# A change to a kernel

A Trainium2 kernel in raw Bass. Each change is traced through the code before it is run; then its result is given, and at the end why.

## The inputs

From the reference program:

~~~python
kernel_name = 'mk_adj_ffn_d1_adj_r2_3ab2ab'
~~~

The reference program's inputs, by name, type and shape:

~~~text
x: float32 [1354, 256]
adj: float32 [1354, 1354]
L0_gnn_weight: float32 [256, 256]
L0_gnn_bias: float32 [256]
L0_ffn_router_w: float32 [256, 8]
L0_ffn_router_b: float32 [8]
L0_ffn_w1: float32 [8, 256, 512]
L0_ffn_b1: float32 [8, 512]
L0_ffn_wg: float32 [8, 512, 512]
L0_ffn_bg: float32 [8, 512]
L0_ffn_wv: float32 [8, 512, 512]
L0_ffn_bv: float32 [8, 512]
L0_ffn_w2: float32 [8, 512, 256]
L0_ffn_b2: float32 [8, 256]
~~~

## The kernel

This version passes the check below. Parts that the changes do not touch are left out, as marked.

~~~python
from contextlib import ExitStack
import concourse.bass as bass
from concourse import mybir
F32 = mybir.dt.float32
F16 = mybir.dt.float16
I32 = mybir.dt.int32
U32 = mybir.dt.uint32
ALU = mybir.AluOpType
ACT = mybir.ActivationFunctionType
AX = mybir.AxisListType.X
EPS = 1e-5
P = 128
S_ADJ = 1024.0
S_W = 64.0
S_X = 2.0
def gnn_moe(nc, x, adj, gnn_w, gnn_b, router_w, router_b, w1, b1, wg, bg, wv, bv, w2, b2, out, rows_dram):
    N, D = x.shape
    E, _, H = w1.shape
    NT = -(-N // P)
    KD, KH = D // P, H // P
    ROW = D + E
    MAXT = (2 * N + E * P) // P
    LIN = MAXT + NT + 3
    C_W1, C_WG, C_WV, C_W2 = 0, KD * H, KD * H + KH * H, KD * H + 2 * KH * H
    C_END = C_W2 + KH * D
    HALF = C_WV
    PIECE = 1024
    assert C_END == 2 * HALF and HALF % PIECE == 0
    PIECES = C_END // PIECE
    CONV0 = 3
    SH = S_X * S_W
    SV = SH * S_W
    H_SB = 4.0 * S_X * S_W
    D_SC = S_ADJ ** -0.5
    OUT_STORES = 16 * NT
    X_PARTS = [(0, 4), (4, N // P)]
    def rows(t):
        return min(P, N - t * P)
    ctx = ExitStack()
    with ctx:
        def sb(name, shape, dt=F32):
            return ctx.enter_context(nc.sbuf_tensor(name, shape, dt))
        def sem(name):
            return ctx.enter_context(nc.semaphore(name))
        bank = [ctx.enter_context(nc.psum_tensor(f"bank{i}", [P, 512], F32)) for i in range(8)]
        ident = sb("ident", [P, P])
        before = sb("before", [P, P], F16)
        ones = sb("ones", [P, P], F16)
# ... lines 49 to 52 left out
        spare = sb("spare", [P, 1])
# ... lines 54 to 94 left out
        seen = sb("seen", [P, NT + 1, E], F16)
# ... lines 96 to 107 left out
        tiles = sb("tiles", [1, E])
        tiles_below = sb("tiles_below", [1, E, E])
        first = sb("first", [1, E])
        skip = sb("skip", [1, E - 1])
        passed = xn1[0:1].rearrange("p s d -> p (s d)")[:, 0:LIN * (E - 1)].rearrange("p (t e) -> p t e", e=E - 1)
        column = sb("column", [1, LIN])
        table = sb("table", [1, 3 * E + 1], I32)
        columns = sb("columns", [1, LIN], I32)
        grid = sb("grid", [P, E * NT])
        is_pad = sb("is_pad", [P, E * NT])
        src = sb("src", [P, E * NT], U32)
        dst = sb("dst", [P, E * NT], U32)
        dst_of = sb("dst_of", [P, LIN], U32)
        w_hi = sb("w_hi", [P, 2, C_END], F16)
        w_lo = sb("w_lo", [P, 2, C_END], F16)
        src_i = sb("src_i", [P, 1], U32)
        dst_i = sb("dst_i", [P, 1], U32)
        gates = sb("gates", [P, LIN, E])
# ... lines 126 to 128 left out
        def view(n, dt=F16):
            w = n * (2 if dt == F32 else 1)
            v = arena[:, used[0]:used[0] + w]
            used[0] += w
            return v.bitcast(F32) if dt == F32 else v
# ... lines 134 to 137 left out
        silu = view(KH * P, F32).rearrange("p (k n) -> p k n", k=KH)
        gated = view(KH * P, F32).rearrange("p (k n) -> p k n", k=KH)
        y_sb = view(D, F32)
        xg = view(ROW, F32)
        gT_hi = view(KH * P).rearrange("p (k n) -> p k n", k=KH)
        gT_lo = view(KH * P).rearrange("p (k n) -> p k n", k=KH)
        x_in = [sem(f"x_in{n}") for n in range(3)]
# ... lines 145 to 150 left out
        consts = sem("consts")
# ... lines 152 to 182 left out
        mask_ready = sem("mask_ready")
        gate_ready = sem("gate_ready")
        rank_psum = sem("rank_psum")
        at_ready = sem("at_ready")
        list_psum = sem("list_psum")
        count_psum = sem("count_psum")
        table_ready = sem("table_ready")
        src_ready = sem("src_ready")
        dst_ready = sem("dst_ready")
        w_zero = sem("w_zero")
        chain = sem("chain")
        w_hi_ready = sem("w_hi_ready")
        w_ready = sem("w_ready")
        first_copied = sem("first_copied")
        src_copied = sem("src_copied")
        dst_kept = sem("dst_kept")
        dst_copied = sem("dst_copied")
        gathered = sem("gathered")
        xg_free = sem("xg_free")
        xT_psum = sem("xT_psum")
        xhi_ready = sem("xhi_ready")
        x_ready = sem("x_ready")
# ... lines 205 to 211 left out
        gated_ready = sem("gated_ready")
# ... lines 213 to 217 left out
        def expert_columns(buf, slot):
            v = buf[:, slot]
            return (v[:, C_W1:C_WG].rearrange("p (k n) -> p k n", k=KD), v[:, C_WG:C_WV].rearrange("p (k n) -> p k n", k=KH),
                    v[:, C_WV:C_W2].rearrange("p (k n) -> p k n", k=KH), v[:, C_W2:C_END].rearrange("p (k n) -> p k n", k=KH))
        def table_at(eng, column, least, most):
            return eng.value_load(table[0:1, bass.ds(column, 1)], min_val=least, max_val=most)
        def expert_pair(eng, pair):
            first_tile = table_at(eng, 2 * pair, 0, MAXT)
            n = [table_at(eng, 2 * pair + (E + slot), 1, NT) for slot in range(2)]
            split_by = [table_at(eng, 2 * pair + (2 * E + slot), 0, MAXT + 2) for slot in range(2)]
            second_tile = nc.s_assert_within(first_tile + n[0], 1, MAXT,
                                             skip_runtime_bounds_check_because="all tiles together are MAXT at most")
            return [(0, 2 * pair, (2 * pair + (E - 1)) % E, first_tile, n[0], split_by[0]),
                    (1, 2 * pair + 1, 2 * pair, second_tile, n[1], split_by[1])]
        @block.sync
        def _(sp):
            for j in range(NT):
                r = rows(j)
                if j >= 4:
                    sp.wait_ge(adj_ready, j - 3)
                sp.dma_start(adj_stage[j % 4][0:r, :], adj[j * P:j * P + r, :]).then_inc(adj_in[j % 4], 16)
            def load_weights(e, g):
                if g == 0:
                    parts = ((w1, C_W1, C_WG), (wg, C_WG, C_WV))
                else:
                    parts = ((wv, C_WV, C_W2), (w2, C_W2, C_END))
                for src, a, b in parts:
                    v = src[bass.ds(e, 1)].rearrange("e (k p) n -> p (e k) n", p=P)
                    sp.dma_start(stage[:, a:b].rearrange("p (k n) -> p k n", k=v.shape[1]), v).then_inc(stage_in[g], 16)
            sp.wait_ge(adj_ready, NT)
            for g in range(2):
                load_weights(0, g)
            for t in range(NT):
                r = rows(t)
                sp.wait_ge(x1_ready, t + 1)
                sp.dma_start(out[t * P:t * P + r, :], x_sb[0:r, t, :]).then_inc(out_written, 16)
                sp.wait_ge(gate_ready, t + 1)
                sp.dma_start(rows_dram[t * P:t * P + r, :], row[0:r, t % 4, :]).then_inc(row_out[t % 4], 16)
            with sp.Fori(1, E) as e:
                for g in range(2):
                    sp.wait_ge(w_ready, 2 * e + (g - 1))
                    load_weights(e, g)
        @block.gpsimd
        def _(pool):
            pool.memset(ident[:], 0.0).then_inc(consts, 1)
            pool.memset(ones[:], 1.0).then_inc(consts, 1)
            pool.memset(eps[:], EPS).then_inc(consts, 1)
            pool.memset(minus_half[:], -0.5).then_inc(consts, 1)
            pool.iota(iota_p[:], [[1, P]], base=0, channel_multiplier=0, allow_small_or_imprecise_dtypes=True).then_inc(consts, 1)
            pool.iota(iota_s[:], [[1, E * NT]], base=0, channel_multiplier=0, allow_small_or_imprecise_dtypes=True).then_inc(consts, 1)
            pool.iota(iota_e[:], [[0, 2], [1, E]], base=0, channel_multiplier=0, allow_small_or_imprecise_dtypes=True).then_inc(consts, 1)
            pool.iota(token1[:], [[P, NT]], base=1, channel_multiplier=1, allow_small_or_imprecise_dtypes=True).then_inc(consts, 1)
            pool.iota(spare[:], [[1, 1]], base=N + 1, channel_multiplier=1, allow_small_or_imprecise_dtypes=True).then_inc(consts, 1)
            pool.memset(below[:], 1.0).then_inc(consts, 1)
            pool.iota(tile_no[:], [[1, LIN]], base=0, channel_multiplier=0, allow_small_or_imprecise_dtypes=True).then_inc(consts, 1)
            pool.wait_ge(consts, 11)
            pool.affine_select(out=ident[:], in_=ident[:], compare_op=ALU.not_equal, fill=1.0, base=0,
                               pattern=[[-1, P]], channel_multiplier=1).then_inc(consts, 1)
            pool.affine_select(out=before[:], in_=ones[:], compare_op=ALU.is_gt, fill=0.0, base=0,
                               pattern=[[1, P]], channel_multiplier=-1).then_inc(consts, 1)
            pool.affine_select(out=below[:], in_=below[:], compare_op=ALU.is_gt, fill=0.0, base=0,
                               pattern=[[1, E], [-1, E]], channel_multiplier=0).then_inc(consts, 1)
            pool.wait_ge(mv_ready, 1)
            pool.tensor_tensor(rstd1[:], mv[:, :, 1], eps[:], ALU.add).then_inc(eps_added, 1)
            pool.wait_ge(eps_added, 1)
            pool.tensor_tensor(rstd1[:], rstd1[:], minus_half[:], ALU.pow).then_inc(rstd1_ready, 1)
            pool.wait_ge(small_in, SMALL)
            for t in range(NT):
                r = rows(t)
                pool.wait_ge(xn1_ready, t + 1)
                pool.tensor_tensor(x_sb[0:r, t, :], x_sb[0:r, t, :], gnn_b_sb[0:r, :], ALU.add).then_inc(xb_ready, 1)
            for w in (w_hi, w_lo):
                pool.memset(w[:, 1, C_W2:C_END].bitcast(F32), 0.0).then_inc(w_zero, 1)
            pool.memset(gates[:, 0, :], 0.0).then_inc(w_zero, 1)
            pool.iota(dst_of[:, 0:1], [[1, 1]], base=N, channel_multiplier=1).then_inc(w_zero, 1)
# ... lines 293 to 307 left out
                                                 w_hi[:, 0, b:b + PIECE // 2], ALU.subtract)
                    if (a + PIECE) % HALF == 0:
                        ins.then_inc(w_ready, 1)
            def gather(c, copied, kept, tile, count):
                pool.tensor_copy(src_i[:], src[:, bass.ds(c, 1)]).then_inc(copied, 1)
                pool.tensor_copy(dst_of[:, bass.ds(tile + 1, 1)], dst[:, bass.ds(c, 1)]).then_inc(kept, 1)
                pool.wait_ge(table_ready, 1)
                pool.wait_ge(copied, count)
                pool.indirect_dma_start(out=xg, out_offset=None, in_=rows_dram,
                                        in_offset=bass.IndirectOffsetOnAxis(ap=src_i[:, 0:1], axis=0)).then_inc(gathered, 16)
            def add_rows(tile1):
                pool.wait_ge(y_ready, tile1 + 1)
                pool.wait_ge(dst_kept, tile1 + 1)
                pool.wait_ge(summed, 16 * tile1 + 16)
                pool.tensor_copy(dst_i[:], dst_of[:, bass.ds(tile1, 1)]).then_inc(dst_copied, 1)
                pool.wait_ge(table_ready, 1)
                pool.wait_ge(dst_copied, tile1 + 1)
                pool.indirect_dma_start(out=out, out_offset=bass.IndirectOffsetOnAxis(ap=dst_i[:, 0:1], axis=0),
                                        in_=y_out[:], in_offset=None, compute_op=ALU.add).then_inc(summed, 16)
            pool.wait_ge(table_ready, 2)
            total = table_at(pool, 3 * E, E, MAXT)
            c0 = pool.value_load(columns[0:1, 0:1], min_val=0, max_val=E * NT - 1)
            pool.wait_ge(src_ready, 1)
            pool.wait_ge(dst_ready, 1)
            pool.wait_ge(w_zero, 4)
            for s in range(4):
                pool.wait_ge(row_out[s], 16 * len(range(s, NT, 4)))
            gather(c0, first_copied, dst_kept, 0, 1)
            pool.wait_ge(out_written, OUT_STORES)
            with pool.Fori(0, total) as i:
                c = pool.value_load(columns[0:1, bass.ds(i + 1, 1)], min_val=0, max_val=E * NT - 1)
                pool.wait_ge(xg_free, i + 1)
                gather(c, src_copied, dst_kept, i + 1, i + 1)
                add_rows(i)
            add_rows(total)
            pool.wait_ge(summed, 16 * total + 32)
            pool.wait_ge(gathered, 16 * total + 16)
        @block.scalar
        def _(act):
            full = (N // P) * P
# ... lines 348 to 355 left out
                act.dma_start(bias_rows[n * E * KH:(n + 1) * E * KH, :], b.rearrange("e (k p) -> (e k) p", p=P)).then_inc(small_in, 16)
            act.dma_start(b2_sb[:], b2.rearrange("e d -> (e d)").partition_broadcast(P).rearrange("p (e d) -> p e d", e=E)).then_inc(small_in, 16)
            act.wait_ge(small_in, SMALL)
            act.wait_ge(consts, 14)
            act.activation(gnn_w_hi[:], gnn_w_sb[:], ACT.Copy, scale=S_W).then_inc(gnn_w_scaled, 1)
            def adj_hi(j):
                r = rows(j)
                act.wait_ge(adj_in[j % 4], 16 * (j // 4 + 1))
                act.activation(adj_split[0:r, 0, j, :], adj_stage[j % 4][0:r, :], ACT.Copy, scale=S_ADJ).then_inc(adj_hi_ready, 1)
            def h_copy(t):
                r = rows(t)
                act.wait_ge(h_psum, t + 1)
                act.activation(h_sb[0:r, t, :], bank[t % 2][0:r, 0:D], ACT.Copy, scale=H_SB / SH).then_inc(h_ready, 1)
# ... lines 369 to 384 left out
            def weights_hi(slot, g, piece):
                a = g * HALF + piece * PIECE
                return act.activation(w_hi[:, slot, a:a + PIECE], stage[:, a:a + PIECE], ACT.Copy, scale=S_W)
            def xT2_copy(t):
                r, s = rows(t), t % 2
                act.wait_ge(xT2_psum, t + 1)
                act.activation(xnT2[:, s, :, 0:r], bank[2][:, 0:KD * P].rearrange("p (k n) -> p k n", k=KD)[:, :, 0:r],
                               ACT.Copy).then_inc(xT2_ready, 1)
            def exps(t):
                r, s = rows(t), t % 2
                act.wait_ge(negm_ready, t + 1)
                act.activation(ex[0:r, s, :], sc[0:r, s, :], ACT.Exp, bias=neg_m[0:r, s:s + 1],
                               accum_out=esum[0:r, s:s + 1]).then_inc(exp_ready, 1)
# ... lines 398 to 409 left out
            def x_hi(i):
                act.wait_ge(xT_psum, i + 1)
                act.activation(xT_hi, bank[7][:, 0:KD * P].rearrange("p (k n) -> p k n", k=KD), ACT.Copy,
                               scale=S_X).then_inc(xhi_ready, 1)
            def weights_hi_group(e, slot, g):
                act.wait_ge(stage_in[g], 32 * e + 64)
                for piece in range(HALF // PIECE):
                    weights_hi(slot, g, piece).then_inc(w_hi_ready, 1)
            def scaled_y(i, e):
                act.wait_ge(table_ready, 1)
                act.wait_ge(y_sb_ready, i + 1)
                act.wait_ge(summed, 16 * i + 16)
                act.activation(y_out[:], y_sb, ACT.Copy, scale=gates[:, bass.ds(i, 1), bass.ds(e, 1)]).then_inc(y_ready, 1)
            def hidden(i, slot):
                for half in range(2):
                    act.wait_ge(hid_psum, 2 * i + (half + 1))
                    for m in (2 * half, 2 * half + 1):
                        ins = act.activation(hT_hi[:, m, :], bank[half][:, (m % 2) * P:(m % 2 + 1) * P], ACT.Identity,
                                             bias=bias_of[:, slot, 0, m:m + 1])
                    ins.then_inc(hid_hi, 1)
                x_hi(i + 1)
            def gated_units(i, slot):
                for f in range(KH + 1):
                    if f < KH:
                        act.wait_ge(gv_psum, KH * i + (f + 1))
                        act.activation(silu[:, f, :], bank[2 + f][:, 0:P], ACT.Silu, scale=1.0 / SV,
                                       bias=bias_of[:, slot, 1, f:f + 1]).then_inc(silu_ready, 1)
                    if f >= 1:
                        act.wait_ge(gated_f32, KH * i + f)
                        act.activation(gT_hi[:, f - 1, :], gated[:, f - 1, :], ACT.Copy,
                                       scale=1.0 / SV).then_inc(gated_hi, 1)
# ... lines 441 to 459 left out
                        with act.If(split_by > 0):
                            weights_hi_group(e, 1 - slot, 1)
                        act.nop()
            scaled_y(table_at(act, 3 * E, E, MAXT), E - 1)
        @block.vector
        def _(dve):
            links = [0]
            def mark(ins):
                links[0] += 1
                ins.then_inc(chain, 1)
                return links[0]
            def after(marked):
                dve.wait_ge(chain, marked)
            dve.memset(y_out[:], 0.0).then_inc(zero_ready, 1)
# ... lines 474 to 492 left out
            def xT1_lo(t):
                r = rows(t)
                dve.wait_ge(xT1_hi, t + 1)
                dve.scalar_tensor_tensor(out=xnT1[:, 1, :, t * P:t * P + r],
                                         in0=bank[2 + t % 2][:, 0:KD * P].rearrange("p (k n) -> p k n", k=KD)[:, :, 0:r],
                                         scalar=S_X, in1=xnT1[:, 0, :, t * P:t * P + r],
                                         op0=ALU.mult, op1=ALU.subtract).then_inc(xT1_ready, 1)
# ... lines 500 to 530 left out
            def weights_lo(slot, g, piece):
                a = g * HALF + piece * PIECE
                return dve.scalar_tensor_tensor(out=w_lo[:, slot, a:a + PIECE], in0=stage[:, a:a + PIECE], scalar=S_W,
                                                in1=w_hi[:, slot, a:a + PIECE], op0=ALU.mult, op1=ALU.subtract)
            def residual(t):
                r, s = rows(t), t % 2
                dve.wait_ge(agg_psum, t + 1)
                dve.wait_ge(xb_ready, t + 1)
                dve.scalar_tensor_tensor(out=x_sb[0:r, t, :], in0=bank[s][0:r, 0:D], scalar=dinv_out[0:r, t:t + 1],
                                         in1=x_sb[0:r, t, :], op0=ALU.mult, op1=ALU.add).then_inc(x1_ready, 1)
            def normalise(t):
                r, s = rows(t), t % 2
                dve.wait_ge(rstd2_ready, t + 1)
                if t >= 4:
                    dve.wait_ge(row_out[t % 4], 16 * (t // 4))
                dve.tensor_scalar(row[0:r, t % 4, 0:D], x_sb[0:r, t, :], mv2[0:r, s, 0:1], rstd2[0:r, s:s + 1],
                                  ALU.subtract, ALU.mult).then_inc(xn2_ready, 1)
            def token_tiles(n, c, p):
# ... lines 549 to 602 left out
                if p >= 0:
                    dve.tensor_scalar(at_p[0:rp, sp_, 1, :], iota_p[0:rp, :], slot_p[0:rp, 1:2], None, ALU.is_equal)
                    for k in range(2):
                        ins = dve.tensor_scalar(at_c[0:rp, sp_, k, :], iota_s[0:rp, :], slot_c[0:rp, k:k + 1],
                                                token1[0:rp, p:p + 1], ALU.is_equal, ALU.mult)
                    ins.then_inc(at_ready, 1)
                if c >= 0:
                    after(c6)
                    dve.scalar_tensor_tensor(out=row[0:rc, c % 4, D:ROW], in0=ex[0:rc, sc_, :], scalar=erec[0:rc, sc_:sc_ + 1],
                                             in1=mask[0:rc, c, :], op0=ALU.mult, op1=ALU.mult).then_inc(gate_ready, 1)
            dve.wait_ge(small_in, SMALL)
            dve.wait_ge(consts, 14)
            for t in range(NT):
                token_tiles(t, t - 2, t - 3)
                normalise(t)
            token_tiles(None, NT - 2, NT - 3)
            token_tiles(None, NT - 1, NT - 2)
            dve.wait_ge(count_psum, 1)
            a1 = mark(dve.tensor_scalar(cnt_i[:], bank[4][0:1, 0:E], float(P - 1), None, ALU.add))
            after(a1)
            a1 = mark(dve.tensor_scalar(cnt_q[:], cnt_i[:], 7, None, ALU.logical_shift_right))
            after(a1)
            a1 = mark(dve.tensor_scalar(tiles[:], cnt_q[:], 1.0, None, ALU.max))
            after(a1)
            a1 = mark(dve.tensor_tensor(tiles_below[:], below[:], tiles[:].unsqueeze(1).to_broadcast([1, E, E]), ALU.mult))
            dve.tensor_copy(table[:, E:2 * E], tiles[:])
            dve.tensor_scalar(skip[:], tiles[:, 0:E - 1], -1.0, float(NT), ALU.mult, ALU.add)
            dve.memset(table[:, 3 * E - 1:3 * E], 0)
            after(a1)
            a1 = mark(dve.tensor_reduce(first[:], tiles_below[:], AX, ALU.add))
            after(a1)
            dve.tensor_copy(table[:, 0:E], first[:])
            dve.tensor_scalar(table[:, 2 * E:3 * E - 1], first[:, 0:E - 1], 2.0, None, ALU.add)
            dve.tensor_tensor(table[:, 3 * E:3 * E + 1], first[:, E - 1:E], tiles[:, E - 1:E], ALU.add).then_inc(table_ready, 1)
            a1 = mark(dve.tensor_tensor(passed, tile_no[:].unsqueeze(2).to_broadcast([1, LIN, E - 1]),
                                        first[:, 1:E].unsqueeze(1).to_broadcast([1, LIN, E - 1]), ALU.is_ge))
            after(a1)
            a1 = mark(dve.tensor_tensor(passed, passed, skip[:].unsqueeze(1).to_broadcast([1, LIN, E - 1]), ALU.mult))
            after(a1)
            a1 = mark(dve.tensor_reduce(column[:], passed, AX, ALU.add))
            after(a1)
            a1 = mark(dve.tensor_tensor(column[:], column[:], tile_no[:], ALU.add))
            after(a1)
            dve.tensor_scalar(columns[:], column[:], float(E * NT - 1), None, ALU.min).then_inc(table_ready, 1)
            token_tiles(None, -1, NT - 1)
            dve.wait_ge(list_psum, NT)
            a1 = mark(dve.tensor_copy(grid[:], bank[5][:, 0:E * NT]))
            for f in range(KH):
                dve.memset(gT_hi[:, f, :], 0.0)
                dve.memset(gT_lo[:, f, :], 0.0).then_inc(gated_ready, 1)
            after(a1)
            dve.tensor_scalar(src[:], grid[:], -1.0, 0.0, ALU.add, ALU.max).then_inc(src_ready, 1)
            a1 = mark(dve.tensor_scalar(is_pad[:], grid[:], 0.0, spare[:, 0:1], ALU.is_equal, ALU.mult))
            after(a1)
            dve.scalar_tensor_tensor(out=dst[:], in0=grid[:], scalar=-1.0, in1=is_pad[:], op0=ALU.add, op1=ALU.add).then_inc(dst_ready, 1)
            def x_lo(i):
                dve.wait_ge(xhi_ready, i + 1)
                dve.scalar_tensor_tensor(out=xT_lo, in0=bank[7][:, 0:KD * P].rearrange("p (k n) -> p k n", k=KD), scalar=S_X,
                                         in1=xT_hi, op0=ALU.mult, op1=ALU.subtract).then_inc(x_ready, 1)
                dve.tensor_copy(gates[:, bass.ds(i + 1, 1), :], xg[:, D:ROW].unsqueeze(1)).then_inc(xg_free, 1)
            def weights_lo_group(e, slot, g):
                n = HALF // PIECE
                if g == 0:
                    after_e = nc.s_assert_within(e + 1, 1, E - 1, skip_runtime_bounds_check_because="it runs where an expert follows")
                    dve.tensor_copy(bias_of[:, slot], biases[:, :, bass.ds(after_e, 1), :].rearrange("p b e k -> p b (e k)"))
                for piece in range(n):
                    dve.wait_ge(w_hi_ready, 2 * n * e + (2 * n + g * n + piece + 1))
                    ins = weights_lo(slot, g, piece)
                ins.then_inc(w_ready, 1)
            def finish_y(i, e):
                dve.wait_ge(y_psum, i + 1)
                dve.scalar_tensor_tensor(out=y_sb, in0=bank[6][:, 0:D], scalar=1.0 / S_W,
                                         in1=b2_sb[:, bass.ds(e, 1), :].rearrange("p e d -> p (e d)"),
                                         op0=ALU.mult, op1=ALU.add).then_inc(y_sb_ready, 1)
            def hidden(i, slot, e_before):
                for half in range(2):
                    dve.wait_ge(hid_hi, 2 * i + (half + 1))
                    for m in (2 * half, 2 * half + 1):
                        ins = dve.scalar_tensor_tensor(out=hT_lo[:, m, :], in0=bank[half][:, (m % 2) * P:(m % 2 + 1) * P],
                                                       scalar=bias_of[:, slot, 0, m:m + 1], in1=hT_hi[:, m, :],
                                                       op0=ALU.add, op1=ALU.subtract)
                    ins.then_inc(hid_ready, 1)
                x_lo(i + 1)
                finish_y(i, e_before)
            def gated_units(i, slot):
                for f in range(KH + 1):
                    if f < KH:
                        dve.wait_ge(silu_ready, KH * i + (f + 1))
                        dve.scalar_tensor_tensor(out=gated[:, f, :], in0=bank[2 + f][:, P:2 * P], scalar=bias_of[:, slot, 2, f:f + 1],
                                                 in1=silu[:, f, :], op0=ALU.add, op1=ALU.mult).then_inc(gated_f32, 1)
                    if f >= 1:
                        dve.wait_ge(gated_hi, KH * i + f)
                        dve.scalar_tensor_tensor(out=gT_lo[:, f - 1, :], in0=gated[:, f - 1, :], scalar=1.0 / SV,
                                                 in1=gT_hi[:, f - 1, :], op0=ALU.mult, op1=ALU.subtract).then_inc(gated_ready, 1)
            dve.wait_ge(gathered, 16)
            x_lo(0)
            with dve.Fori(0, E // 2) as pair:
                for slot, e, e_before, t0, n, split_by in expert_pair(dve, pair):
# ... lines 701 to 712 left out
                        with dve.If(split_by > 0):
                            weights_lo_group(e, 1 - slot, 1)
                        dve.nop()
            finish_y(table_at(dve, 3 * E, E, MAXT), E - 1)
        @block.tensor
        def _(pe):
            def three(o, a_hi, a_lo, b_hi, b_lo, start, stop):
                pe.matmul(o, a_hi, b_hi, start=start, stop=False, skip_group_check=True)
                pe.matmul(o, a_hi, b_lo, start=False, stop=False, skip_group_check=True)
                return pe.matmul(o, a_lo, b_hi, start=False, stop=stop, skip_group_check=True)
            pe.wait_ge(consts, 14)
            pe.wait_ge(small_in, SMALL)
            nb = 3 * E * KH
            pe.transpose(bank[7][:, 0:nb], bias_rows[:, :], ident[0:nb, 0:nb]).then_inc(bias_T, 1)
            def xT1(t):
                r = rows(t)
                pe.wait_ge(xn1_ready, t + 1)
                if t >= 2:
                    pe.wait_ge(xT1_ready, t - 1)
                for k in range(KD):
                    ins = pe.transpose(bank[2 + t % 2][:, k * P:k * P + r], xn1[0:r, t % 2, k * P:(k + 1) * P], ident[0:r, 0:r])
                ins.then_inc(xT1_psum, 1)
            def h_rows(t):
                r = rows(t)
                pe.wait_ge(xT1_ready, t + 1)
                if t == 0:
                    pe.wait_ge(dve_consts, 1)
                if t >= 2:
                    pe.wait_ge(h_ready, t - 1)
                for k in range(KD):
                    ins = three(bank[t % 2][0:r, 0:D], xnT1[:, 0, k, t * P:t * P + r], xnT1[:, 1, k, t * P:t * P + r],
                                gnn_w_hi[:, k, :], gnn_w_lo[:, k, :], k == 0, k == KD - 1)
                ins.then_inc(h_psum, 1)
            def degrees(j):
                rj = rows(j)
                pe.wait_ge(adj_ready, j + 1)
                for t in range(NT):
                    r = rows(t)
                    for part in range(2):
                        ins = pe.matmul(bank[6][0:r, t:t + 1], adj_split[0:rj, part, j, t * P:t * P + r], ones[0:rj, 0:1],
                                        start=(j == 0 and t == 0 and part == 0), stop=(j == NT - 1 and part == 1), skip_group_check=True)
                return ins
# ... lines 755 to 774 left out
            def xT2(t):
                r, s = rows(t), t % 2
                pe.wait_ge(xn2_ready, t + 1)
                if t >= 1:
                    pe.wait_ge(xT2_ready, t)
                for k in range(KD):
                    ins = pe.transpose(bank[2][:, k * P:k * P + r], row[0:r, t % 4, k * P:(k + 1) * P], ident[0:r, 0:r])
                ins.then_inc(xT2_psum, 1)
            def score(t):
                r, s = rows(t), t % 2
                pe.wait_ge(xT2_ready, t + 1)
                if t >= 1:
                    pe.wait_ge(negm_ready, t)
                for k in range(KD):
                    ins = pe.matmul(bank[3][0:r, 0:E], xnT2[:, s, k, 0:r], router_w_sb[:, k, :], start=(k == 0), stop=(k == KD - 1))
                ins.then_inc(score_psum, 1)
            def ranks(t):
                r = rows(t)
                pe.wait_ge(mask_ready, t + 1)
                if 1 <= t < NT - 1:
                    pe.wait_ge(at_ready, t)
                pe.matmul(bank[4][0:r, 0:E], before[0:r, 0:r], mask[0:r, t, :], start=True, stop=False)
                pe.matmul(bank[4][0:r, 0:E], ones[:, 0:r], seen[:, t, :], start=False, stop=True).then_inc(rank_psum, 1)
            def listing(t):
                r, s = rows(t), t % 2
                pe.wait_ge(at_ready, t + 1)
                for k in range(2):
                    ins = pe.matmul(bank[5][:, 0:E * NT], at_p[0:r, s, k, :], at_c[0:r, s, k, :],
                                    start=(t == 0 and k == 0), stop=(t == NT - 1 and k == 1), skip_group_check=True)
                ins.then_inc(list_psum, 1)
            for t in range(NT + 2):
                if t < NT:
# ... lines 807 to 819 left out
            score(NT - 1)
            ranks(NT - 2)
            listing(NT - 3)
            pe.wait_ge(mask_ready, NT)
            pe.wait_ge(at_ready, NT - 1)
            pe.matmul(bank[4][:, 0:E], ones[:, :], seen[:, NT, :], start=True, stop=True).then_inc(count_psum, 1)
            pe.wait_ge(table_ready, 1)
            ranks(NT - 1)
            listing(NT - 2)
            listing(NT - 1)
            def xT(i):
                pe.wait_ge(gathered, 16 * i + 16)
                for k in range(KD):
                    ins = pe.transpose(bank[7][:, k * P:(k + 1) * P], xg[:, k * P:(k + 1) * P], ident[:, :])
                ins.then_inc(xT_psum, 1)
            pe.wait_ge(bias_ready, 1)
            pe.wait_ge(w_zero, 4)
            xT(0)
            def output_layer(i, slot):
                w2_h, w2_l = expert_columns(w_hi, slot)[3], expert_columns(w_lo, slot)[3]
                for f in range(KH):
                    pe.wait_ge(gated_ready, KH * i + (f + 1))
                    ins = three(bank[6][:, 0:D], gT_hi[:, f, :], gT_lo[:, f, :], w2_h[:, f, :], w2_l[:, f, :],
                                f == 0, f == KH - 1)
                ins.then_inc(y_psum, 1)
            def expert_tile(i, e, slot, slot_before):
                w1_h, wg_h, wv_h, _ = expert_columns(w_hi, slot)
                w1_l, wg_l, wv_l, _ = expert_columns(w_lo, slot)
                pe.wait_ge(w_ready, 2 * e + 2)
                pe.wait_ge(x_ready, i + 1)
                for half in range(2):
                    for m in (2 * half, 2 * half + 1):
                        for k in range(KD):
                            c = slice(m * P, (m + 1) * P)
                            ins = three(bank[half][:, (m % 2) * P:(m % 2 + 1) * P], w1_h[:, k, c], w1_l[:, k, c],
                                        xT_hi[:, k, :], xT_lo[:, k, :], m % 2 == 0 and k == 0, k == KD - 1)
                    ins.then_inc(hid_psum, 1)
                xT(i + 1)
                output_layer(i, slot_before)
                def gate_value(f, k):
                    c = slice(f * P, (f + 1) * P)
                    three(bank[2 + f][:, 0:P], wg_h[:, k, c], wg_l[:, k, c], hT_hi[:, k, :], hT_lo[:, k, :], k == 0, k == KH - 1)
                    return three(bank[2 + f][:, P:2 * P], wv_h[:, k, c], wv_l[:, k, c], hT_hi[:, k, :], hT_lo[:, k, :],
                                 False, k == KH - 1)
                pe.wait_ge(hid_ready, 2 * i + 1)
                for k in range(2):
                    for f in range(KH):
                        gate_value(f, k)
                pe.wait_ge(hid_ready, 2 * i + 2)
                for f in range(KH):
                    for k in range(2, KH):
                        ins = gate_value(f, k)
                    ins.then_inc(gv_psum, 1)
# ... lines 873 to 876 left out
                        with pe.Fori(t0 + 1, t0 + n) as i:
                            expert_tile(i, e, slot, slot)
                        pe.nop()
            output_layer(table_at(pe, 3 * E, E, MAXT), (E - 1) % 2)
SMALL = 16 * 8
_INS = ["x", "adj", "L0_gnn_weight", "L0_gnn_bias", "L0_ffn_router_w", "L0_ffn_router_b", "L0_ffn_w1", "L0_ffn_b1",
        "L0_ffn_wg", "L0_ffn_bg", "L0_ffn_wv", "L0_ffn_bv", "L0_ffn_w2", "L0_ffn_b2"]
def kernel(**inputs):
# ... lines 885 to 890 left out
    for name in _INS:
        a = _np.ascontiguousarray(inputs[name])
        arrays[f"in_{name}"] = a
        args.append(nc.dram_tensor(f"in_{name}", a.shape, _mybir.dt.from_np(a.dtype), kind="ExternalInput").ap())
    n, d = inputs["x"].shape
    e = inputs["L0_ffn_b1"].shape[0]
    args.append(nc.dram_tensor("out", (n + P, d), _mybir.dt.float32, kind="ExternalOutput").ap())
    args.append(nc.dram_tensor("rows", (n, d + e), _mybir.dt.float32, kind="Internal").ap())
# ... lines 899 to 902 left out
~~~

## The check

Each version is built for the chip and then run in the instruction-level simulator with its race detector on. The run must end, and the outputs must be finite and agree with the reference within bounds. A version can fail by a data race, a semaphore race, a deadlock, NaN or inf, wrong values, a read of memory that it has not written, or a refusal by the build. The simulator fills memory that was never written with NaN and refuses most reads of bytes that still belong to an earlier tile.

## Change 1, to the kernel above

~~~diff
--- before.py
+++ after.py
@@ -111,7 +111,9 @@
         skip = sb("skip", [1, E - 1])
         passed = xn1[0:1].rearrange("p s d -> p (s d)")[:, 0:LIN * (E - 1)].rearrange("p (t e) -> p t e", e=E - 1)
         column = sb("column", [1, LIN])
-        table = sb("table", [1, 3 * E + 1], I32)
+        follows = sb("follows", [1, E // 2])
+        parts = sb("parts", [1, E // 2])
+        table = sb("table", [1, E // 2 + 1], I32)
         columns = sb("columns", [1, LIN], I32)
         grid = sb("grid", [P, E * NT])
         is_pad = sb("is_pad", [P, E * NT])
@@ -138,6 +140,7 @@
         silu = view(KH * P, F32).rearrange("p (k n) -> p k n", k=KH)
         gated = view(KH * P, F32).rearrange("p (k n) -> p k n", k=KH)
         y_sb = view(D, F32)
+        landing = view(ROW, F32)
         xg = view(ROW, F32)
         gT_hi = view(KH * P).rearrange("p (k n) -> p k n", k=KH)
         gT_lo = view(KH * P).rearrange("p (k n) -> p k n", k=KH)
@@ -198,7 +201,7 @@
         dst_kept = sem("dst_kept")
         dst_copied = sem("dst_copied")
         gathered = sem("gathered")
-        xg_free = sem("xg_free")
+        xg_ready = sem("xg_ready")
         xT_psum = sem("xT_psum")
         xhi_ready = sem("xhi_ready")
         x_ready = sem("x_ready")
@@ -219,16 +222,18 @@
             v = buf[:, slot]
             return (v[:, C_W1:C_WG].rearrange("p (k n) -> p k n", k=KD), v[:, C_WG:C_WV].rearrange("p (k n) -> p k n", k=KH),
                     v[:, C_WV:C_W2].rearrange("p (k n) -> p k n", k=KH), v[:, C_W2:C_END].rearrange("p (k n) -> p k n", k=KH))
-        def table_at(eng, column, least, most):
-            return eng.value_load(table[0:1, bass.ds(column, 1)], min_val=least, max_val=most)
+        def tiles_in_all(eng):
+            return eng.value_load(table[0:1, E // 2:E // 2 + 1], min_val=E, max_val=MAXT)
         def expert_pair(eng, pair):
-            first_tile = table_at(eng, 2 * pair, 0, MAXT)
-            n = [table_at(eng, 2 * pair + (E + slot), 1, NT) for slot in range(2)]
-            split_by = [table_at(eng, 2 * pair + (2 * E + slot), 0, MAXT + 2) for slot in range(2)]
-            second_tile = nc.s_assert_within(first_tile + n[0], 1, MAXT,
-                                             skip_runtime_bounds_check_because="all tiles together are MAXT at most")
-            return [(0, 2 * pair, (2 * pair + (E - 1)) % E, first_tile, n[0], split_by[0]),
-                    (1, 2 * pair + 1, 2 * pair, second_tile, n[1], split_by[1])]
+            word = eng.value_load(table[0:1, bass.ds(pair, 1)], min_val=0, max_val=(1 << 15) - 1)
+            def field(value, least, most):
+                return nc.s_assert_within(value, least, most, skip_runtime_bounds_check_because="the word was packed from such values")
+            t0 = field(word & 63, 0, MAXT)
+            n0 = field((word >> 6) & 15, 1, NT)
+            n1 = field((word >> 10) & 15, 1, NT)
+            t1 = nc.s_assert_within(t0 + n0, 1, MAXT, skip_runtime_bounds_check_because="all tiles together are MAXT at most")
+            return [(0, 2 * pair, (2 * pair + (E - 1)) % E, t0, n0, t0 + 2),
+                    (1, 2 * pair + 1, 2 * pair, t1, n1, (t1 + 2) * (word >> 14))]
         @block.sync
         def _(sp):
             for j in range(NT):
@@ -269,14 +274,16 @@
             pool.iota(token1[:], [[P, NT]], base=1, channel_multiplier=1, allow_small_or_imprecise_dtypes=True).then_inc(consts, 1)
             pool.iota(spare[:], [[1, 1]], base=N + 1, channel_multiplier=1, allow_small_or_imprecise_dtypes=True).then_inc(consts, 1)
             pool.memset(below[:], 1.0).then_inc(consts, 1)
+            pool.memset(follows[:], float(1 << 14)).then_inc(consts, 1)
             pool.iota(tile_no[:], [[1, LIN]], base=0, channel_multiplier=0, allow_small_or_imprecise_dtypes=True).then_inc(consts, 1)
-            pool.wait_ge(consts, 11)
+            pool.wait_ge(consts, 12)
             pool.affine_select(out=ident[:], in_=ident[:], compare_op=ALU.not_equal, fill=1.0, base=0,
                                pattern=[[-1, P]], channel_multiplier=1).then_inc(consts, 1)
             pool.affine_select(out=before[:], in_=ones[:], compare_op=ALU.is_gt, fill=0.0, base=0,
                                pattern=[[1, P]], channel_multiplier=-1).then_inc(consts, 1)
             pool.affine_select(out=below[:], in_=below[:], compare_op=ALU.is_gt, fill=0.0, base=0,
                                pattern=[[1, E], [-1, E]], channel_multiplier=0).then_inc(consts, 1)
+            pool.memset(follows[:, E // 2 - 1:E // 2], 0.0).then_inc(consts, 1)
             pool.wait_ge(mv_ready, 1)
             pool.tensor_tensor(rstd1[:], mv[:, :, 1], eps[:], ALU.add).then_inc(eps_added, 1)
             pool.wait_ge(eps_added, 1)
@@ -308,13 +315,15 @@
                                                  w_hi[:, 0, b:b + PIECE // 2], ALU.subtract)
                     if (a + PIECE) % HALF == 0:
                         ins.then_inc(w_ready, 1)
-            def gather(c, copied, kept, tile, count):
+            def gather(to):
+                pool.indirect_dma_start(out=to, out_offset=None, in_=rows_dram,
+                                        in_offset=bass.IndirectOffsetOnAxis(ap=src_i[:, 0:1], axis=0)).then_inc(gathered, 16)
+            def gather_column(c, copied, tile, count):
                 pool.tensor_copy(src_i[:], src[:, bass.ds(c, 1)]).then_inc(copied, 1)
-                pool.tensor_copy(dst_of[:, bass.ds(tile + 1, 1)], dst[:, bass.ds(c, 1)]).then_inc(kept, 1)
+                pool.tensor_copy(dst_of[:, bass.ds(tile + 1, 1)], dst[:, bass.ds(c, 1)]).then_inc(dst_kept, 1)
                 pool.wait_ge(table_ready, 1)
                 pool.wait_ge(copied, count)
-                pool.indirect_dma_start(out=xg, out_offset=None, in_=rows_dram,
-                                        in_offset=bass.IndirectOffsetOnAxis(ap=src_i[:, 0:1], axis=0)).then_inc(gathered, 16)
+                gather(landing)
             def add_rows(tile1):
                 pool.wait_ge(y_ready, tile1 + 1)
                 pool.wait_ge(dst_kept, tile1 + 1)
@@ -324,24 +333,34 @@
                 pool.wait_ge(dst_copied, tile1 + 1)
                 pool.indirect_dma_start(out=out, out_offset=bass.IndirectOffsetOnAxis(ap=dst_i[:, 0:1], axis=0),
                                         in_=y_out[:], in_offset=None, compute_op=ALU.add).then_inc(summed, 16)
-            pool.wait_ge(table_ready, 2)
-            total = table_at(pool, 3 * E, E, MAXT)
-            c0 = pool.value_load(columns[0:1, 0:1], min_val=0, max_val=E * NT - 1)
-            pool.wait_ge(src_ready, 1)
-            pool.wait_ge(dst_ready, 1)
-            pool.wait_ge(w_zero, 4)
             for s in range(4):
                 pool.wait_ge(row_out[s], 16 * len(range(s, NT, 4)))
-            gather(c0, first_copied, dst_kept, 0, 1)
+            pool.wait_ge(src_ready, 1)
+            gather(xg)
+            pool.wait_ge(dst_ready, 1)
+            pool.tensor_copy(dst_of[:, 1:2], dst[:, 0:1]).then_inc(dst_kept, 1)
+            pool.wait_ge(table_ready, 2)
+            total = tiles_in_all(pool)
+            c1 = pool.value_load(columns[0:1, 1:2], min_val=0, max_val=E * NT - 1)
+            pool.wait_ge(gathered, 16)
+            pool.tensor_copy(gates[:, 1, :], xg[:, D:ROW])
+            gather_column(c1, first_copied, 1, 1)
+            pool.wait_ge(w_zero, 4)
             pool.wait_ge(out_written, OUT_STORES)
             with pool.Fori(0, total) as i:
-                c = pool.value_load(columns[0:1, bass.ds(i + 1, 1)], min_val=0, max_val=E * NT - 1)
-                pool.wait_ge(xg_free, i + 1)
-                gather(c, src_copied, dst_kept, i + 1, i + 1)
+                left, kept = i + 1, i + 2
+                pool.wait_ge(gathered, 16 * i + 32)
+                c = pool.value_load(columns[0:1, bass.ds(kept, 1)], min_val=0, max_val=E * NT - 1)
+                pool.wait_ge(table_ready, 1)
+                pool.wait_ge(xT_psum, left)
+                pool.tensor_copy(xg[:, 0:D], landing[:, 0:D])
+                pool.tensor_copy(gates[:, bass.ds(kept, 1), :], landing[:, D:ROW].unsqueeze(1)).then_inc(xg_ready, 1)
+                pool.wait_ge(xg_ready, left)
+                gather_column(c, src_copied, kept, left)
                 add_rows(i)
             add_rows(total)
             pool.wait_ge(summed, 16 * total + 32)
-            pool.wait_ge(gathered, 16 * total + 16)
+            pool.wait_ge(gathered, 16 * total + 32)
         @block.scalar
         def _(act):
             full = (N // P) * P
@@ -356,7 +375,7 @@
                 act.dma_start(bias_rows[n * E * KH:(n + 1) * E * KH, :], b.rearrange("e (k p) -> (e k) p", p=P)).then_inc(small_in, 16)
             act.dma_start(b2_sb[:], b2.rearrange("e d -> (e d)").partition_broadcast(P).rearrange("p (e d) -> p e d", e=E)).then_inc(small_in, 16)
             act.wait_ge(small_in, SMALL)
-            act.wait_ge(consts, 14)
+            act.wait_ge(consts, 16)
             act.activation(gnn_w_hi[:], gnn_w_sb[:], ACT.Copy, scale=S_W).then_inc(gnn_w_scaled, 1)
             def adj_hi(j):
                 r = rows(j)
@@ -460,7 +479,7 @@
                         with act.If(split_by > 0):
                             weights_hi_group(e, 1 - slot, 1)
                         act.nop()
-            scaled_y(table_at(act, 3 * E, E, MAXT), E - 1)
+            scaled_y(tiles_in_all(act), E - 1)
         @block.vector
         def _(dve):
             links = [0]
@@ -611,31 +630,41 @@
                     dve.scalar_tensor_tensor(out=row[0:rc, c % 4, D:ROW], in0=ex[0:rc, sc_, :], scalar=erec[0:rc, sc_:sc_ + 1],
                                              in1=mask[0:rc, c, :], op0=ALU.mult, op1=ALU.mult).then_inc(gate_ready, 1)
             dve.wait_ge(small_in, SMALL)
-            dve.wait_ge(consts, 14)
+            dve.wait_ge(consts, 16)
             for t in range(NT):
                 token_tiles(t, t - 2, t - 3)
                 normalise(t)
             token_tiles(None, NT - 2, NT - 3)
             token_tiles(None, NT - 1, NT - 2)
+            token_tiles(None, -1, NT - 1)
+            for f in range(KH):
+                dve.memset(gT_hi[:, f, :], 0.0)
+                dve.memset(gT_lo[:, f, :], 0.0).then_inc(gated_ready, 1)
+            dve.wait_ge(list_psum, NT)
+            a1 = mark(dve.tensor_scalar(src[:], bank[5][:, 0:E * NT], -1.0, 0.0, ALU.add, ALU.max))
+            after(a1)
+            dve.tensor_copy(src_i[:], src[:, 0:1]).then_inc(src_ready, 1)
             dve.wait_ge(count_psum, 1)
             a1 = mark(dve.tensor_scalar(cnt_i[:], bank[4][0:1, 0:E], float(P - 1), None, ALU.add))
+            dve.tensor_copy(grid[:], bank[5][:, 0:E * NT])
             after(a1)
             a1 = mark(dve.tensor_scalar(cnt_q[:], cnt_i[:], 7, None, ALU.logical_shift_right))
             after(a1)
             a1 = mark(dve.tensor_scalar(tiles[:], cnt_q[:], 1.0, None, ALU.max))
+            b1_ = mark(dve.tensor_scalar(is_pad[:], grid[:], 0.0, spare[:, 0:1], ALU.is_equal, ALU.mult))
             after(a1)
             a1 = mark(dve.tensor_tensor(tiles_below[:], below[:], tiles[:].unsqueeze(1).to_broadcast([1, E, E]), ALU.mult))
-            dve.tensor_copy(table[:, E:2 * E], tiles[:])
-            dve.tensor_scalar(skip[:], tiles[:, 0:E - 1], -1.0, float(NT), ALU.mult, ALU.add)
-            dve.memset(table[:, 3 * E - 1:3 * E], 0)
+            a2 = mark(dve.scalar_tensor_tensor(out=parts[:], in0=tiles[:, 0::2], scalar=64.0, in1=follows[:], op0=ALU.mult, op1=ALU.add))
             after(a1)
             a1 = mark(dve.tensor_reduce(first[:], tiles_below[:], AX, ALU.add))
-            after(a1)
-            dve.tensor_copy(table[:, 0:E], first[:])
-            dve.tensor_scalar(table[:, 2 * E:3 * E - 1], first[:, 0:E - 1], 2.0, None, ALU.add)
-            dve.tensor_tensor(table[:, 3 * E:3 * E + 1], first[:, E - 1:E], tiles[:, E - 1:E], ALU.add).then_inc(table_ready, 1)
+            a2 = mark(dve.scalar_tensor_tensor(out=parts[:], in0=tiles[:, 1::2], scalar=1024.0, in1=parts[:], op0=ALU.mult, op1=ALU.add))
+            after(a2)
+            dve.tensor_tensor(table[:, 0:E // 2], parts[:], first[:, 0::2], ALU.add)
+            dve.tensor_tensor(table[:, E // 2:E // 2 + 1], first[:, E - 1:E], tiles[:, E - 1:E], ALU.add).then_inc(table_ready, 1)
+            dve.tensor_scalar(skip[:], tiles[:, 0:E - 1], -1.0, float(NT), ALU.mult, ALU.add)
             a1 = mark(dve.tensor_tensor(passed, tile_no[:].unsqueeze(2).to_broadcast([1, LIN, E - 1]),
                                         first[:, 1:E].unsqueeze(1).to_broadcast([1, LIN, E - 1]), ALU.is_ge))
+            dve.scalar_tensor_tensor(out=dst[:], in0=grid[:], scalar=-1.0, in1=is_pad[:], op0=ALU.add, op1=ALU.add).then_inc(dst_ready, 1)
             after(a1)
             a1 = mark(dve.tensor_tensor(passed, passed, skip[:].unsqueeze(1).to_broadcast([1, LIN, E - 1]), ALU.mult))
             after(a1)
@@ -644,22 +673,10 @@
             a1 = mark(dve.tensor_tensor(column[:], column[:], tile_no[:], ALU.add))
             after(a1)
             dve.tensor_scalar(columns[:], column[:], float(E * NT - 1), None, ALU.min).then_inc(table_ready, 1)
-            token_tiles(None, -1, NT - 1)
-            dve.wait_ge(list_psum, NT)
-            a1 = mark(dve.tensor_copy(grid[:], bank[5][:, 0:E * NT]))
-            for f in range(KH):
-                dve.memset(gT_hi[:, f, :], 0.0)
-                dve.memset(gT_lo[:, f, :], 0.0).then_inc(gated_ready, 1)
-            after(a1)
-            dve.tensor_scalar(src[:], grid[:], -1.0, 0.0, ALU.add, ALU.max).then_inc(src_ready, 1)
-            a1 = mark(dve.tensor_scalar(is_pad[:], grid[:], 0.0, spare[:, 0:1], ALU.is_equal, ALU.mult))
-            after(a1)
-            dve.scalar_tensor_tensor(out=dst[:], in0=grid[:], scalar=-1.0, in1=is_pad[:], op0=ALU.add, op1=ALU.add).then_inc(dst_ready, 1)
             def x_lo(i):
                 dve.wait_ge(xhi_ready, i + 1)
                 dve.scalar_tensor_tensor(out=xT_lo, in0=bank[7][:, 0:KD * P].rearrange("p (k n) -> p k n", k=KD), scalar=S_X,
                                          in1=xT_hi, op0=ALU.mult, op1=ALU.subtract).then_inc(x_ready, 1)
-                dve.tensor_copy(gates[:, bass.ds(i + 1, 1), :], xg[:, D:ROW].unsqueeze(1)).then_inc(xg_free, 1)
             def weights_lo_group(e, slot, g):
                 n = HALF // PIECE
                 if g == 0:
@@ -694,7 +711,6 @@
                         dve.wait_ge(gated_hi, KH * i + f)
                         dve.scalar_tensor_tensor(out=gT_lo[:, f - 1, :], in0=gated[:, f - 1, :], scalar=1.0 / SV,
                                                  in1=gT_hi[:, f - 1, :], op0=ALU.mult, op1=ALU.subtract).then_inc(gated_ready, 1)
-            dve.wait_ge(gathered, 16)
             x_lo(0)
             with dve.Fori(0, E // 2) as pair:
                 for slot, e, e_before, t0, n, split_by in expert_pair(dve, pair):
@@ -713,14 +729,14 @@
                         with dve.If(split_by > 0):
                             weights_lo_group(e, 1 - slot, 1)
                         dve.nop()
-            finish_y(table_at(dve, 3 * E, E, MAXT), E - 1)
+            finish_y(tiles_in_all(dve), E - 1)
         @block.tensor
         def _(pe):
             def three(o, a_hi, a_lo, b_hi, b_lo, start, stop):
                 pe.matmul(o, a_hi, b_hi, start=start, stop=False, skip_group_check=True)
                 pe.matmul(o, a_hi, b_lo, start=False, stop=False, skip_group_check=True)
                 return pe.matmul(o, a_lo, b_hi, start=False, stop=stop, skip_group_check=True)
-            pe.wait_ge(consts, 14)
+            pe.wait_ge(consts, 16)
             pe.wait_ge(small_in, SMALL)
             nb = 3 * E * KH
             pe.transpose(bank[7][:, 0:nb], bias_rows[:, :], ident[0:nb, 0:nb]).then_inc(bias_T, 1)
@@ -791,7 +807,7 @@
             def ranks(t):
                 r = rows(t)
                 pe.wait_ge(mask_ready, t + 1)
-                if 1 <= t < NT - 1:
+                if t >= 1:
                     pe.wait_ge(at_ready, t)
                 pe.matmul(bank[4][0:r, 0:E], before[0:r, 0:r], mask[0:r, t, :], start=True, stop=False)
                 pe.matmul(bank[4][0:r, 0:E], ones[:, 0:r], seen[:, t, :], start=False, stop=True).then_inc(rank_psum, 1)
@@ -820,21 +836,18 @@
             score(NT - 1)
             ranks(NT - 2)
             listing(NT - 3)
-            pe.wait_ge(mask_ready, NT)
-            pe.wait_ge(at_ready, NT - 1)
-            pe.matmul(bank[4][:, 0:E], ones[:, :], seen[:, NT, :], start=True, stop=True).then_inc(count_psum, 1)
-            pe.wait_ge(table_ready, 1)
             ranks(NT - 1)
             listing(NT - 2)
             listing(NT - 1)
-            def xT(i):
-                pe.wait_ge(gathered, 16 * i + 16)
+            pe.matmul(bank[4][:, 0:E], ones[:, :], seen[:, NT, :], start=True, stop=True).then_inc(count_psum, 1)
+            def xT(i, rows_there):
+                pe.wait_ge(*rows_there)
                 for k in range(KD):
                     ins = pe.transpose(bank[7][:, k * P:(k + 1) * P], xg[:, k * P:(k + 1) * P], ident[:, :])
                 ins.then_inc(xT_psum, 1)
             pe.wait_ge(bias_ready, 1)
             pe.wait_ge(w_zero, 4)
-            xT(0)
+            xT(0, (gathered, 16))
             def output_layer(i, slot):
                 w2_h, w2_l = expert_columns(w_hi, slot)[3], expert_columns(w_lo, slot)[3]
                 for f in range(KH):
@@ -854,7 +867,7 @@
                             ins = three(bank[half][:, (m % 2) * P:(m % 2 + 1) * P], w1_h[:, k, c], w1_l[:, k, c],
                                         xT_hi[:, k, :], xT_lo[:, k, :], m % 2 == 0 and k == 0, k == KD - 1)
                     ins.then_inc(hid_psum, 1)
-                xT(i + 1)
+                xT(i + 1, (xg_ready, i + 1))
                 output_layer(i, slot_before)
                 def gate_value(f, k):
                     c = slice(f * P, (f + 1) * P)
@@ -877,7 +890,7 @@
                         with pe.Fori(t0 + 1, t0 + n) as i:
                             expert_tile(i, e, slot, slot)
                         pe.nop()
-            output_layer(table_at(pe, 3 * E, E, MAXT), (E - 1) % 2)
+            output_layer(tiles_in_all(pe), (E - 1) % 2)
 SMALL = 16 * 8
 _INS = ["x", "adj", "L0_gnn_weight", "L0_gnn_bias", "L0_ffn_router_w", "L0_ffn_router_b", "L0_ffn_w1", "L0_ffn_b1",
         "L0_ffn_wg", "L0_ffn_bg", "L0_ffn_wv", "L0_ffn_bv", "L0_ffn_w2", "L0_ffn_b2"]
~~~

### Trace

1. The diff, hunk by hunk.
 - Buffers: `table` shrinks from 3E+1 to E/2+1 words; `follows` and `parts` are new `[1, E//2]` tiles; `landing` is a new arena view.
 - Semaphore: `xg_free` becomes `xg_ready`.
 - `expert_pair`: one packed word per pair, unpacked by masks and shifts.
 - Pool setup: `follows` memsets; `consts` targets become 12 and 16.
 - Pool gathers: the first goes to `xg` from `src_i`, later ones to `landing`, copied on to `xg` and `gates`.
 - ACT: `consts` 16, and the final load uses `tiles_in_all`.
 - DVE: list handling moves ahead of the counts, the table is packed, and `wait_ge(gathered, 16)` and the `gates` copy go.
 - PE: `ranks` waits for every t ≥ 1, the count matmul moves after the listings, `pe.wait_ge(table_ready, 1)` goes, and `xT` takes its wait as an argument.

2. Constants. Formerly 11 increments came before the Pool wait and 3 `affine_select` after it, 14 in all. Now there are 12, then 3, then the memset of the last `follows` element: 16. That memset overwrites an element of the earlier memset, but `pool.wait_ge(consts, 12)` stands between. All targets agree.

3. Packing. The word is first + 64·n0 + 1024·n1 + 16384·follows. `word & 63`, `>> 6 & 15`, `>> 10 & 15` and `>> 14` undo it while first is below 64 and the counts below 16; `MAXT` and `NT` are asserted ranges. The bound `(1 << 15) - 1` fits. For the last pair follows is 0, so slot 1 gets split_by 0, as the old memset of `table[:, 3E-1]` gave. Every value stays below 2^24, exact in fp32.

4. Is the moved PE sequence a deadlock? `ranks(NT-1)` waits `at_ready` NT-1, which `token_tiles(None, NT-1, NT-2)` supplies before DVE needs `rank_psum` NT. `listing(NT-1)` waits `at_ready` NT, from `token_tiles(None, -1, NT-1)`. The count matmul follows on PE, and DVE waits `list_psum` NT before `count_psum`. No cycle appears. Reuse of bank 4 is covered by the `at_ready` NT wait in `listing(NT-1)`, as far as the partly omitted `token_tiles` shows.

5. First gather. DVE writes `src`, passes `after(a1)`, copies column 0 to `src_i` and raises `src_ready`; Pool waits for it. Pool next rewrites `src_i` in `gather_column(c1, ...)`, after `gathered` 16. On trip 0 it waits `gathered` 32 before rewriting it again, on a middle trip i 16i+32. At the end there are total+2 gathers, and the final wait is 16·total+32. The counts agree.

6. Is `xg` overwritten under PE? Trip 0 waits `xT_psum` 1, so xT(0) has read it. The copy to `xg` and then the `gates` copy, which raises `xg_ready`, precede xT(1)'s wait for 1. Each Q7 core starts the second copy after its share of the first, so the increment covers both. `landing` is regathered only after `xg_ready` ≥ i+1. `gates[:, 1, :]` is written before the loop; ACT reads it at i=1 after `summed` 32, raised by a DMA that Pool issues only after its wait for `first_copied` 1, which a later Pool copy raises. This place closes.

7. DVE arithmetic, with tiles_below taking chain number k. The first `parts` instruction is k+1. Then `after(a1)` waits chain ≥ k only. The reduce to `first` is k+2. The second `parts` instruction is k+3, and its `in1=parts[:]` reads what k+1 wrote. Does a wait cover k+1? The name `a2` held it but is reassigned by k+3 before any `after(a2)`. The printed wait is one short, so a same-engine read-after-write has no semaphore. The Trainium skill, on the Vector engine, says the DRAIN does not make such a read safe, though it also says one intervening DVE op removed the stale read in its measurement; the reduce is such an op. The chip may therefore return right values, but no wait orders the accesses.

8. The neighbours close by contrast. `grid` is unmarked, but `after` on `cnt_q`, marked later on the same engine, precedes `is_pad`. `is_pad` carries its own number, and `after(a1)` on tiles_below, a later number, precedes `dst`. `first` (k+2) is covered by `after(a2)` at k+3 before the table writes. `skip` is covered by the mark on `passed`.

9. The table's readers. DVE raises `table_ready` at the `E // 2` entry.
 - Pool waits `table_ready` 2 before `tiles_in_all(pool)`.
 - DVE's own loads come after later chain waits, such as the one before `columns`.
 - ACT's wait before its pair loop may lie in omitted lines and is not judged.
 - PE: the removed `pe.wait_ge(table_ready, 1)` guarded bank 4 and also the loads in `expert_pair(pe, pair)`.
 
 What remains for PE before the pair loop is `bias_ready`, `w_zero` 4 and, in `xT(0, (gathered, 16))`, the first gather. Formerly `gathered` 16 also implied the table, since Pool waited `table_ready` 2 before gathering. Now that gather follows `src_ready`, which DVE raises before it even waits for `count_psum`. Nothing printed orders PE's load of `table` after DVE's write. Lines 873 to 876 are omitted; a wait there is not excluded, though four lines must hold the pair loop, the `expert_pair` header, the first tile call and an enclosing block for the deeper `pe.Fori`.

10. Would PE actually read too early? The gather needs about 2 µs of fixed DMA time, while DVE needs some ten tiny operations with waits, so the values may often be right. The order is still only one of timing. If the table were late, the loop bounds would be garbage.

11. Space and legality. `landing` adds ROW·4 bytes per partition of arena; the total cannot be formed from printed lines. Pool operands are all SBUF, and DVE's `src` instruction has one PSUM input. Nothing refuses here.

12. Weighing. Two unordered accesses stand: `parts` read at k+3 with only k waited for, visible on every schedule, and PE's load of `table` without its former wait. Both are missing orderings rather than cycles or wrong formulas, and a race detector should meet `parts` first. A data race is forecast.

Verdict before the run: it fails with a data race (chance of passing: 10 in 100).

### Result

The version failed with a data race.

~~~text
RaceCondition: Single-core race (core 0)
READ(parts) without proper synchronization with prior op WRITE(parts) which is DVE instruction #338, but this READ is only synchronized with DVE instructions through #337.
Prior Instruction I-1594 : DVE TensorScalarPtr out=[dt.float32@parts_set:[[4, 1], [1, 4]]] in=[dt.float32@tiles_set:[[8, 1], [2, 4]], 64, dt.float32@follows_set:[[4, 1], [1, 4]]] op0=AluOpType.mult reverse0=False op1=AluOpType.add reverse1=False apply_transpose=False is_tensor_scalar_addr=False is_scalar_tensor_tensor=True is_tensor_tensor_scan=False negate_second_output=False  update:S[chain]++1
Current Instruction I-1597 : DVE TensorScalarPtr out=[dt.float32@parts_set:[[4, 1], [1, 4]]] in=[dt.float32@tiles_set+1:[[8, 1], [2, 4]], 1024, dt.float32@parts_set:[[4, 1], [1, 4]]] op0=AluOpType.mult reverse0=False op1=AluOpType.add reverse1=False apply_transpose=False is_tensor_scalar_addr=False is_scalar_tensor_tensor=True is_tensor_tensor_scan=False negate_second_output=False  update:S[chain]++1
~~~

## Trying a fix

Step 7 found this fault: DVE #338 (I-1594) is the first `parts` write, chain k+1, while `after(a1)` reaches only k, #337, before I-1597 reads it. Waiting on `a2` there covers both. Step 9's uncovered PE load of `table` is the same kind of slip and is mended before `xT(0, (gathered, 16))`.

~~~diff
--- before.py
+++ after.py
@@ -656,5 +656,5 @@
             a1 = mark(dve.tensor_tensor(tiles_below[:], below[:], tiles[:].unsqueeze(1).to_broadcast([1, E, E]), ALU.mult))
             a2 = mark(dve.scalar_tensor_tensor(out=parts[:], in0=tiles[:, 0::2], scalar=64.0, in1=follows[:], op0=ALU.mult, op1=ALU.add))
-            after(a1)
+            after(a2)
             a1 = mark(dve.tensor_reduce(first[:], tiles_below[:], AX, ALU.add))
             a2 = mark(dve.scalar_tensor_tensor(out=parts[:], in0=tiles[:, 1::2], scalar=1024.0, in1=parts[:], op0=ALU.mult, op1=ALU.add))
@@ -848,4 +848,5 @@
             pe.wait_ge(bias_ready, 1)
             pe.wait_ge(w_zero, 4)
+            pe.wait_ge(table_ready, 1)
             xT(0, (gathered, 16))
             def output_layer(i, slot):
~~~

Waiting for k+1 covers both `tiles_below` and the first `parts` write, and adds no increment. The PE wait is raised by DVE after `count_psum`, which PE has already issued, so no cycle forms; through `xT_psum` it likely orders ACT's loads too. Remaining risk lies in the arena: `landing` enlarges it, and the earlier `gT_hi` and `gT_lo` memsets may meet omitted users of the same bytes. A pass is more likely than a second fault. Chance of passing: 77 in 100.

The patched version passed the check.

The run confirms that the two edits together satisfy the check; it was not run on a chip. `after(a2)` cures the `parts` fault. No run tested the PE wait alone, and calling that load uncovered guesses at lines 873 to 876, as "likely orders ACT's loads" does at omitted ACT lines. Placed before `xT(0, (gathered, 16))`, the wait gives up the overlap of the first transposes with the table; directly after it would serve PE's load too.

## Why change 1 failed

The rule comes from the message and the Trainium skill's Vector engine page: with no explicit drain between, a read on the Vector engine of what that engine wrote needs a semaphore wait that covers the write. Before the change `parts` did not exist, and the operands of each `table` write were covered by a wait.

Harm on a chip is unclear: the skill also says that one intervening DVE op removed the stale read in its measurement, and the `tensor_reduce` stands between the two.

The trace in hindsight. Step 7 decided the case and holds.

Steps 9 and 10 named a second fault, PE's load of `table` without its former wait. The failing run stopped at `parts` and does not show it. The patched version puts `pe.wait_ge(table_ready, 1)` back before `xT(0, (gathered, 16))`, so it lacks that gap. Whether the omitted lines held a wait stays open, since the run that left this one out stopped at `parts`.

Steps 2, 3, 5, 6 and 8 concern code that the patched version keeps in substance, and the check raised no complaint there. Step 4 rested partly on the omitted body of `token_tiles`, step 9 on lines 873 to 876.

To carry over. When chained DVE instructions are marked on one counting semaphore, check for each operand that an earlier DVE instruction wrote that the number waited for is at least the number of its writer or, where the writer is unmarked, of an instruction marked after it, unless another wait or an explicit drain covers the write. This matters above all where an instruction is marked after the one whose number is waited for.
